# A change to a kernel

A Trainium2 kernel in raw Bass. Each change is traced through the code before it is run; then its result is given, and at the end why.

## The inputs

From the reference program:

~~~python
kernel_name = 'mk_xattn_ffn_d4_seqx_r8_913e8e'
~~~

The reference program's inputs, by name, type and shape:

~~~text
x: float32 [8, 256, 128]
ctx_1024: float32 [8, 64, 128]
L0_xattn_Wq: float32 [128, 128]
L0_xattn_Wkv: float32 [128, 16]
L0_xattn_Wo: float32 [128, 128]
L0_ffn_norm_g: float32 [128]
L0_ffn_norm_b: float32 [128]
L0_ffn_slot_g: float32 [128]
L0_ffn_slot_b: float32 [128]
L0_ffn_scale: float32 [1]
L0_ffn_slot_embeds: float32 [16, 64, 128]
L0_ffn_Wg: float32 [16, 128, 256]
L0_ffn_bg: float32 [16, 256]
L0_ffn_Wu: float32 [16, 128, 256]
L0_ffn_bu: float32 [16, 256]
L0_ffn_Wd: float32 [16, 256, 128]
L0_ffn_bd: float32 [16, 128]
L1_xattn_w_sim: float32 [384]
L1_xattn_b_sim: float32 [1]
L1_xattn_W_qv: float32 [512, 128]
L1_xattn_b_qv: float32 [128]
L1_ffn_gate_w: float32 [64, 128]
L1_ffn_gate_bias: float32 [64]
L1_ffn_Wg: float32 [64, 88, 128]
L1_ffn_Wu: float32 [64, 88, 128]
L1_ffn_Wd: float32 [64, 128, 88]
L1_ffn_Sg: float32 [176, 128]
L1_ffn_Su: float32 [176, 128]
L1_ffn_Sd: float32 [128, 176]
L2_xattn_Wq_w: float32 [128, 128]
L2_xattn_Wq_b: float32 [128]
L2_xattn_Wk_w: float32 [128, 128]
L2_xattn_Wk_b: float32 [128]
L2_xattn_Wv_w: float32 [128, 128]
L2_xattn_Wv_b: float32 [128]
L2_ffn_router_w: float32 [8, 128]
L2_ffn_w1: float32 [128, 1536]
L2_ffn_w2: float32 [1536, 128]
L3_xattn_Wk: float32 [128, 128]
L3_xattn_Wv: float32 [128, 128]
L3_xattn_bv: float32 [128]
L3_xattn_Wq: float32 [128, 128]
L3_xattn_bq: float32 [128]
L3_xattn_Wo: float32 [128, 128]
L3_xattn_bo: float32 [128]
L3_ffn_w1: float32 [512, 128]
L3_ffn_conv_w: float32 [512, 1, 3]
L3_ffn_conv_b: float32 [512]
L3_ffn_w2: float32 [128, 512]
~~~

## The kernel

This version passes the check below. Parts that the changes do not touch are left out, as marked.

~~~python
from contextlib import ExitStack
import concourse.bass as bass
from concourse import mybir
ALU = mybir.AluOpType
ACT = mybir.ActivationFunctionType
AX = mybir.AxisListType
F32 = mybir.dt.float32
BF16 = mybir.dt.bfloat16
F32R = mybir.dt.float32r
P = 128
B, N, D = 8, 256, 128
C = 64
T = B * N
NT = T // P
TB = N // P
NG = NT // 4
H0, HD = 16, D // 16
E0, S0, F0 = 16, 64, 256
ES = E0 * S0
# ... lines 20 to 26 left out
E2 = 8
# ... lines 28 to 31 left out
EPS = 1e-5
MAGIC = 1.5 * 2.0 ** 23
# ... lines 34 to 39 left out
STEPS0 = 2 * E0
def build_program(nc, A, out):
    with ExitStack() as ctx:
# ... lines 43 to 46 left out
        psum = ctx.enter_context(nc.psum_tensor("psum", [P, 8, 512], F32))
        X = sb("X", [P, NT, D])
        xn = sb("xn", [P, NT, D])
        xnT = sb("xnT", [P, T])
# ... lines 51 to 58 left out
        mv = sb("mv", [P, NT, 2])
        veps = sb("veps", [P, NT])
# ... lines 61 to 73 left out
        w1f = seT[:, 0:HID3]
        w2f = seT[:, HID3:2 * HID3].rearrange("p (c o) -> p c o", c=NC3)
        slot_gs = sb("slot_gs", [P, 2])
        ebias = sb("ebias", [P, E0, 5])
# ... lines 78 to 86 left out
        rw2 = sb("rw2", [P, E2])
# ... lines 88 to 126 left out
        def bank(k):
            return psum[:, k, :]
# ... lines 129 to 148 left out
        slotsT = carve(E0, B, S0)
# ... lines 150 to 221 left out
        pr2 = carve(NT, E2)
        best2 = carve(NT, 8)
        rest2 = carve(NT, E2)
        cw2 = carve(NT, E2)
        rs2 = carve(2, NT)
        cpk = carve(NT, 3 * E2, dt=BF16)
        cT = carve(T, dt=BF16)
# ... lines 229 to 247 left out
        w2q = carve(NC3, D, dt=BF16)
        convB = carve(4, HID3)
        taken[0] = 20000
        w3f = carve(3, HID3)
# ... lines 252 to 267 left out
        w2_in = sem("w2_in")
# ... lines 269 to 272 left out
        xh_hi = sem("xh_hi")
        xh_lo = sem("xh_lo")
# ... lines 275 to 282 left out
        x_done = sem("x_done")
        ln_var = sem("ln_var")
        ln_rstd = sem("ln_rstd")
        ln_xn = sem("ln_xn")
# ... lines 287 to 351 left out
        rl_mm = sem("rl_mm")
        rl_sig = sem("rl_sig")
        rw_done = sem("rw_done")
        rw_tp = sem("rw_tp")
        rw_sb = sem("rw_sb")
# ... lines 357 to 383 left out
        wq_done = sem("wq_done")
# ... lines 385 to 391 left out
        w3_made = sem("w3_made")
# ... lines 393 to 412 left out
        def norm_half(q, half):
            return xall[:, half, 512 * q:512 * q + 512]
# ... lines 415 to 443 left out
        REST = ["wqv", "gw1", "sgT", "suT", "sdT", "wq2", "wk2", "wv2", "rw2", "wq3", "wk3", "wv3", "wo3", "w1f", "w2f"]
        @block.sync
        def _(sp):
# ... lines 447 to 464 left out
            for dst, name in ((wqv, "wqv"), (gw1, "gw1"), (sgT, "sgT"), (suT, "suT"), (sdT, "sdT"), (wq2, "wq2"), (wk2, "wk2"),
                              (wv2, "wv2"), (rw2, "rw2"), (wq3, "wq3"), (wk3, "wk3"), (wv3, "wv3"), (wo3, "wo3")):
# ... lines 467 to 478 left out
            sp.dma_start(w1f, A["w1f"]).then_inc(w_rest, 16)
            sp.dma_start(w2f, A["w2f"]).then_inc(w_rest, 16)
            with sp.Fori(1, E0 // 2 - 1) as i:
# ... lines 482 to 485 left out
            load_edn(E0 - 1, 1, STEPS0 - 4)
            sp.wait_ge(x_done, 2 * NT)
# ... lines 488 to 498 left out
            sp.dma_start(w2all, A["w2"]).then_inc(w2_in, 16)
# ... lines 500 to 505 left out
            sp.wait_ge(x_done, 4 * NT)
            sp.wait_ge(w2_in, 16)
            sp.dma_start(convB, A["conv"].partition_broadcast(P)).then_inc(w2_in, 16)
            ot = out.rearrange("(t p) d -> p t d", p=P)
            for g in range(NG):
                sp.wait_ge(x_done, 7 * NT + 4 * g + 4)
# ... lines 512 to 514 left out
        def _(pool):
            step = [0]
            def then(ins):
                step[0] += 1
                ins.then_inc(pool_step, 1)
                pool.wait_ge(pool_step, step[0])
            pool.memset(neghalf[:, :], -0.5)
            pool.memset(epst[:, :], EPS)
# ... lines 523 to 525 left out
            pool.affine_select(out=ident[:, :], in_=ident[:, :], compare_op=ALU.not_equal, fill=1.0, base=0,
# ... lines 527 to 530 left out
                                    pattern=[[-HD, H0]], channel_multiplier=1))
            then(pool.affine_select(out=headmask[:, :], in_=headmask[:, :], compare_op=ALU.is_ge, fill=0.0, base=HD - 1,
                                    pattern=[[HD, H0]], channel_multiplier=-1))
            then(pool.tensor_tensor(rowmask[:, :], headmask[:, 0:H0 // 2], headmask[:, H0 // 2:H0], ALU.add))
            pool.memset(vstrip, 0.0)
            then(pool.memset(ostrip, 0.0))
            for par in range(2):
                for r in range(2):
                    at = 16 * par + HD * r
                    last = pool.memset(ostrip[C * r:C * r + C, par, at:at + HD], 1.0)
            last.then_inc(consts, 1)
            pool.wait_ge(consts, 2)
            pool.tensor_copy(identb[:, :], ident[:, :])
# ... lines 544 to 549 stand in the diff
                    if g >= 1 and not applied_behind(L, g - 1):
                        pool.wait_ge(ln_xn, NG * L + g)
                    if L == 1:
                        pool.wait_ge(ln_tp, g + 1)
                    then(pool.tensor_tensor(xn[:, s, :], X[:, s, :], wide(mv[:, s, 0:1], 4, D), ALU.subtract))
                    pool.tensor_tensor(xn[:, s, :], xn[:, s, :], wide(rstd[:, s].unsqueeze(2), 4, D), ALU.mult).then_inc(ln_xn, 1)
            def gate_up0_low(n, k, f):
                pool.wait_ge(wgu_hi, n + 1)
                pool.tensor_tensor(wgu_pair(f, 1), egu_part(k, f), wgu_pair(f, 0).bitcast(F32), ALU.subtract).then_inc(wgu_lo, 1)
            def experts0_low():
                gate_up0_low(0, 0, 0)
                def shifted(b, j):
                    if j == 0:
                        pool.wait_ge(row_sb, b + 1)
                    part = logit_part(b, 2 * j, 2)
                    pool.tensor_tensor(part, part, wide(shift_row(b).unsqueeze(1), 2, N), ALU.subtract).then_inc(pt_shifted, 1)
# ... lines 566 to 575 left out
                with pool.Fori(2, E0 // 2 - 1) as i:
                    expert_pair(i)
                expert_pair(E0 // 2 - 1, True)
                for j in range(4):
                    shifted(B - 1, j)
            def gate_up1_low(c, slot):
                pool.wait_ge(wgu_hi, c + 1 + STEPS0)
                pool.tensor_tensor(wgu[:, slot, 1, :], w1gu(slot), wgu[:, slot, 0, :].bitcast(F32), ALU.subtract).then_inc(wgu_lo, 1)
            def down1_low(c, slot):
                pool.wait_ge(wdn_hi, c + 1)
                pool.tensor_tensor(wdn[:, slot, 1, :], w1dn(slot), wdn[:, slot, 0, :].bitcast(F32), ALU.subtract).then_inc(wdn_lo, 1)
            def hidden1_low(n, s):
                pool.wait_ge(hh_hi, n + 1)
                pool.tensor_tensor(hh[:, s % 4, 1, :], h1[:, s % 2, :], hh[:, s % 4, 0, :].bitcast(F32), ALU.subtract).then_inc(hh_lo, 1)
            def experts1_low():
                gate_up1_low(0, 0)
                down1_low(0, 0)
                for m in range(2 * NG):
                    pool.wait_ge(sil_s, m + 1)
                    pool.tensor_tensor(uS[0:I1, m, :], uS[0:I1, m, :], silS[0:I1, m, :], ALU.mult).then_inc(hs_done, 1)
                for q in range(NG):
                    r = slice(4 * q, 4 * q + 4)
                    pool.wait_ge(rw_done, q + 1)
                    pool.tensor_copy(rw[:, r, 1, :], rw[:, r, 0, :]).then_inc(rw_twice, 1)
                for g in range(NG):
                    pool.wait_ge(sd_sb, g + 1)
                    r = slice(4 * g, 4 * g + 4)
                    pool.tensor_tensor(X[:, r, :], X[:, r, :], oT[:, 512 * g:512 * g + 512].rearrange("p (t d) -> p t d", t=4), ALU.add)
# ... lines 604 to 610 left out
                            hidden1_low(j * (4 * RG) + (s - 1), s - 1)
                        if s % 4 == 3 and weights:
                            down1_low(j * RG + ahead, ahead % 2)
                chunk_group(0)
                with pool.Fori(1, NC1 // RG - 1) as j:
                    chunk_group(j)
                chunk_group(NC1 // RG - 1, True)
                hidden1_low(UNITS1 - 1, UNITS1 - 1)
            def hidden2_low(n):
                pool.wait_ge(hh_hi, DONE1 + n + 1)
                pool.tensor_tensor(hh[:, n % 4, 1, :], h2[:, n % 2, :], hh[:, n % 4, 0, :].bitcast(F32), ALU.subtract).then_inc(hh_lo, 1)
            def w2_low(part):
# ... lines 623 to 628 stand in the diff
            def quantised_norm():
                def scaled(g):
                    s = slice(4 * g, 4 * g + 4)
                    pool.wait_ge(qi_done, 2 * g + 1)
                    pool.tensor_tensor(qa[:, s, :], xn[:, s, :], wide(qs3[:, s].unsqueeze(2), 4, D), ALU.mult).then_inc(ln_rstd, 1)
# ... lines 634 to 639 stand in the diff
                        scaled(0)
                    pool.tensor_tensor(xn[:, s, :], xn[:, s, :], wide(rstd[:, s].unsqueeze(2), 4, D), ALU.mult).then_inc(ln_xn, 1)
                    if g >= 2:
                        scaled(g - 1)
                scaled(NG - 1)
            for L in range(LAYERS):
                if L == 7:
                    pool.wait_ge(x_done, NT * 6)
                    edges = xpad[:, :, :].rearrange("p h (b n) -> p h b n", b=B)
                    pool.memset(edges[:, :, :, 0:1].bitcast(F32), 0.0)
                    pool.memset(edges[:, :, :, N + 1:N + 2].bitcast(F32), 0.0)
                    pool.memset(share.bitcast(F32), 1.0 / 32.0).then_inc(pool_made, 1)
                    quantised_norm()
                    continue
                if L == 0:
                    def keys(b):
                        pool.tensor_tensor(kbd[:, b], wide(krep[:, b * C:(b + 1) * C].unsqueeze(1), H0 // 2, C),
                                           wide(rowmask[:, :].unsqueeze(2), H0 // 2, C), ALU.mult).then_inc(kbd_done[1], 1)
# ... lines 658 to 669 left out
                    then(pool.tensor_tensor(slot_n, slot_raw, wide(smv[:, :, 0:1], ES // P, D), ALU.subtract))
                    pool.tensor_tensor(slot_n, slot_n, wide(srstd[:, 1, :].unsqueeze(2), ES // P, D), ALU.mult).then_inc(se_n, 1)
# ... lines 672 to 675 left out
                if L == 1:
                    for k in range(4 * B):
                        pool.wait_ge(brec_done, k + 1)
                        pool.tensor_tensor(qb[:, k % 4], qb[:, k % 4], wide(recB[:, k % 4].unsqueeze(2), 2, N), ALU.mult)\
# ... lines 680 to 683 left out
                    pool.wait_ge(xh_lo, E0)
                    pool.memset(eo[:, :, :, D:D + 1], 1.0).then_inc(pool_made, 1)
                if L == 2:
                    then(pool.memset(sel1, 0.0))
                    per_expert = sel1.rearrange("p a (e i) -> p (a e) i", i=8)
                    then(pool.affine_select(out=per_expert, in_=per_expert, compare_op=ALU.not_equal, fill=1.0, base=0,
                                            pattern=[[-1, E1], [0, 8]], channel_multiplier=1))
                    pool.affine_select(out=per_expert, in_=per_expert, compare_op=ALU.not_equal, fill=1.0, base=-E1,
                                       pattern=[[-1, E1], [0, 8]], channel_multiplier=1).then_inc(pool_made, 1)
                    pool.wait_ge(bt_norm, 1)
                    pool.tensor_tensor(X[:, :, :], X[:, :, :], wide(rows[:, ROW["qv1_b"], :].unsqueeze(1), NT, D), ALU.add)\
                        .then_inc(xbias_done, 1)
                if L == 3:
                    experts1_low()
                if L == 4:
                    pool.wait_ge(x_done, NT * L)
                    then(pool.memset(sel2, 0.0))
                    per_expert = sel2.rearrange("p g (e i) -> p (g e) i", i=P // 4)
                    for part in range(3):
                        last = pool.affine_select(out=per_expert, in_=per_expert, compare_op=ALU.not_equal, fill=1.0, base=-E2 * part,
                                                  pattern=[[-1, E2], [0, P // 4]], channel_multiplier=1)
                        if part < 2:
                            then(last)
# ... lines 707 to 714 stand in the diff
                        pool.wait_ge(w3_hi, k + 1)
                        pool.tensor_tensor(hh[:, k, 1, :], w3f[:, k, :], hh[:, k, 0, :].bitcast(F32), ALU.subtract).then_inc(w3_lo, 1)
        @block.scalar
        def _(act):
            def copy(dst, src):
                return act.activation(dst, src, ACT.Copy)
            def load_table(func):
                act.activation(unused[:, :], epst[:, 0:1], func)
            def ln_evac_group(L, g):
                act.wait_ge(ln_tp, NG * L + g + 1)
                dst = xnT[:, 512 * g:512 * g + 512]
                if L == 1:
# ... lines 727 to 736 left out
            def token_rows(g):
                act.wait_ge(ln_tp, g + 1)
                copy(xnT[:, 512 * g:512 * g + 512], bank(4)).then_inc(ln_xnT, 1)
# ... lines 740 to 850 left out
            with act.Fori(2, E0 // 2 - 1) as i:
                expert_pair(i)
            expert_pair(E0 // 2 - 1, True)
            load_table(ACT.Exp)
            eo_evac(E0 - 2, 0, E0 // 2 - 1)
            eo_evac(E0 - 1, 1)
            combine_exp(0)
            eo_low(E0 // 2 - 2)
            eo_low(E0 // 2 - 1)
# ... lines 860 to 890 left out
            for g in range(NG):
                r = slice(512 * g, 512 * g + 512)
                act.wait_ge(ln_tp, NG * 3 + g + 1)
                copy(xnT[:, r], bank(LN_BANKS[3][g])).then_inc(ln_xnT, 1)
                copy(norm_half(g, 0), bank(LN_BANKS[3][g])).then_inc(xh_hi, 1)
            act.wait_ge(x_done, 3 * NT)
            for hf in range(2):
                act.wait_ge(rl_mm, hf + 1)
                act.activation(sc1[:, 8 * hf:8 * hf + 8, :], bank(hf).rearrange("p (t e) -> p t e", e=E1), ACT.Sigmoid).then_inc(rl_sig, 1)
# ... lines 900 to 919 left out
            gate_up1_high(0, 0, 8 * E0 + 16)
            down1_high(0, 0, 8 * E0 + 16)
# ... lines 922 to 932 left out
            for q in range(NG):
                act.wait_ge(rw_tp, q + 1)
# ... lines 935 to 938 left out
            def chunk_group1(j, last=False):
                for s in range(4 * RG):
# ... lines 941 to 946 left out
                    if s % 4 == 0 and weights:
                        gate_up1_high(j * RG + ahead, ahead % 2, j * (8 * RG) + (8 * E0 + 16 * (ahead // 2) + 16))
                    if s % 4 == 2 and weights:
                        down1_high(j * RG + ahead, ahead % 2, j * (8 * RG) + (8 * E0 + 16 * (ahead // 2) + 16))
# ... lines 951 to 964 left out
            def w2_high(part):
                c = slice(NC2 // 4 * part, NC2 // 4 * (part + 1))
# ... lines 967 to 975 left out
            act.wait_ge(w2_in, 16)
# ... lines 977 to 993 left out
            load_table(ACT.Sigmoid)
            act.wait_ge(qk2_mm, 4)
            act.activation(v3T.rearrange("p b (r j) -> p b r j", r=2), twice(bank(5)), ACT.Identity,
                           bias=cols[:, COL["v3_b"]:COL["v3_b"] + 1]).then_inc(qk2_sb, 1)
            act.wait_ge(qk2_mm, 5)
            copy(kq3, bank(4)).then_inc(qk2_sb, 1)
            for hf in range(2):
                act.wait_ge(v2_mm, 3 + hf)
                copy(vo3[:, B // 2 * hf:B // 2 * (hf + 1), :].rearrange("p b d -> p (b d)"), bank(5 - hf)).then_inc(v2_sb, 1)
            load_table(ACT.Sigmoid)
            for g in range(NG):
                r = slice(512 * g, 512 * g + 512)
# ... lines 1006 to 1022 stand in the diff
            for n in range(UNITS2 - 1):
                hidden2_high(n)
            for q in range(NG):
                if q == 1:
                    hidden2_high(UNITS2 - 1)
                act.wait_ge(down_done, DONE1 + UNITS2 - NG + q + 1)
                copy(o2T[:, 512 * q:512 * q + 512], bank(4 + q)).then_inc(o2_sb, 1)
            act.wait_ge(w3_made, 1)
            for k in range(3):
                copy(hh[:, k, 0, :], w3f[:, k, :]).then_inc(w3_hi, 1)
            copy(cbias, convB[0:C, 3, :]).then_inc(w3_hi, 1)
            load_table(ACT.Exp)
# ... lines 1035 to 1083 left out
        def _(dve):
            step = [0]
            def then(ins):
                step[0] += 1
                ins.then_inc(dve_step, 1)
                dve.wait_ge(dve_step, step[0])
            def ln_stats(L, g):
                ts = range(4 * g, 4 * g + 4)
                if L == 0:
                    dve.wait_ge(x_in[g], 16)
                if L > 0:
                    dve.wait_ge(x_done, NT * (L - 1) + 4 * g + 4)
                for t in ts:
                    last = dve.bn_stats(stats[:, t, :], X[:, t, :])
# ... lines 1098 to 1103 stand in the diff
                    dve.tensor_scalar(veps[:, s], mv[:, s, 1], 1.0 + EPS, EPS * EPS, ALU.mult, ALU.add).then_inc(ln_var, 1)
                else:
                    dve.tensor_scalar(veps[:, s], mv[:, s, 1], EPS, None, ALU.add).then_inc(ln_var, 1)
            def ln_apply(L, g):
                dve.wait_ge(ln_rstd, NG * L + g + 1)
                if g >= 1 and applied_behind(L, g - 1):
                    dve.wait_ge(ln_xn, NG * L + g)
                for t in range(4 * g, 4 * g + 4):
                    last = dve.tensor_scalar(xn[:, t, :], X[:, t, :], mv[:, t, 0:1], rstd[:, t:t + 1], ALU.subtract, ALU.mult)
                last.then_inc(ln_xn, 1)
            def norm_behind(L, t):
                if L == 7 and t == NT - 1:
# ... lines 1116 to 1128 left out
                if t == NT - 1 and L == 3:
                    norm_low(3, 0)
                    norm_low(3, 1)
                if t == NT - 1 and L != 1:
                    ln_apply(L, NG - 1)
            def norm_low(L, g):
                dve.wait_ge(xh_hi, E0 + NG * (L // 2 - 1) + g + 1)
                dve.tensor_tensor(norm_half(g, 1), bank(LN_BANKS[L][g]), norm_half(g, 0).bitcast(F32), ALU.subtract).then_inc(xh_lo, 1)
            def output_groups(L, base):
                for g in range(NG):
                    r = slice(4 * g, 4 * g + 4)
                    dve.wait_ge(ffn_tp, base + g + 1)
                    dve.tensor_tensor(X[:, r, :], bank(g).rearrange("p (t d) -> p t d", t=4), X[:, r, :], ALU.add).then_inc(x_done, 4)
# ... lines 1142 to 1144 left out
            def token_scales(g):
                r = slice(4 * g, 4 * g + 4)
                dve.wait_ge(ln_xn, NG * 7 + g + 1)
                then(dve.tensor_reduce(am3[:, r], xn[:, r, :], AX.X, ALU.max, apply_absolute_value=True))
                then(dve.tensor_scalar(am3[:, r], am3[:, r], 1e-5, None, ALU.max))
                dve.tensor_scalar(rs3[:, r], am3[:, r], 1.0 / 127.0, None, ALU.mult)
                then(dve.reciprocal(qs3[:, r], am3[:, r]))
                dve.tensor_scalar(qs3[:, r], qs3[:, r], 127.0, None, ALU.mult).then_inc(qi_done, 1)
            def token_integers(g):
                r = slice(4 * g, 4 * g + 4)
                dve.wait_ge(ln_rstd, NG * 7 + g + 1)
                then(dve.tensor_scalar(qa[:, r, :], qa[:, r, :], MAGIC, MAGIC + 127.0, ALU.add, ALU.min))
                dve.tensor_scalar(qa[:, r, :], qa[:, r, :], MAGIC - 128.0, MAGIC, ALU.max, ALU.subtract).then_inc(qi_done, 1)
            def token_low(g):
                dve.wait_ge(xq_hi, g + 1)
                dve.tensor_tensor(padded(1, g), bank(2 + g % 2).rearrange("p (b n) -> p b n", b=2), padded(0, g).bitcast(F32), ALU.subtract)\
                    .then_inc(xq_lo, 1)
            def slot_stats():
# ... lines 1163 to 1169 left out
                dve.tensor_scalar(srstd[:, 0, :], smv[:, :, 1], EPS, None, ALU.add).then_inc(se_var, 1)
                dve.tensor_scalar(slot_gs[:, :], cols[:, COL["slot_g"]:COL["slot_g"] + 2], scal[:, 0:1], None, ALU.mult).then_inc(se_n, 1)
# ... lines 1172 to 1175 left out
            dve.tensor_tensor(kbd[:, 0], wide(krep[:, 0:C].unsqueeze(1), H0 // 2, C),
                              wide(rowmask[:, :].unsqueeze(2), H0 // 2, C), ALU.mult).then_inc(kbd_done[0], 1)
            ln_stats(0, 1)
            def bmax(k):
# ... lines 1180 to 1182 left out
                for c in range(2):
                    last = dve.tensor_tensor_reduce(
                        out=logit_part(k // 4, 2 * (k % 4) + c, 1).rearrange("p a n -> p (a n)"), in0=psum[:, k % 3, N * c:N * c + N],
                        in1=wide(zero[:, :], N), scale=-1.0, scalar=3.0e38, op0=ALU.add, op1=ALU.min,
                        accum_out=nmB[:, k % 4, c:c + 1])
                last.then_inc(bmax_done, 1)
            for t in range(NT + 3):
                if t < NT:
# ... lines 1191 to 1195 left out
                    dve.tensor_tensor(simS[:, t % 2], sim, wide(mx0[:, t % 2, :].unsqueeze(2), H0, C), ALU.subtract).then_inc(sim_used, 1)
# ... lines 1197 to 1200 left out
                if 2 <= t <= NT + 1:
# ... lines 1202 to 1204 left out
                    dve.tensor_tensor(y0T[:, u % 2, :], psum[:, 6, 0:P], rden0, ALU.mult).then_inc(y_ready, 1)
                if t >= 3:
                    u = t - 3
                    dve.wait_ge(out_ready, u + 1)
                    dve.tensor_tensor(X[:, u, :], X[:, u, :], psum[:, 7, 0:D], ALU.add).then_inc(x_done, 1)
# ... lines 1210 to 1234 left out
            def slot_halves(e, k):
# ... lines 1236 to 1238 left out
                r = slice(512 * k, 512 * k + 512)
                dve.tensor_copy(xall[:, 0, r], slots_e).then_inc(xh_hi, 1)
                dve.wait_ge(xh_hi, e + 1)
                dve.tensor_tensor(xall[:, 1, r], slots_e, xall[:, 0, r].bitcast(F32), ALU.subtract).then_inc(xh_lo, 1)
            def hidden0(n, e, f):
# ... lines 1244 to 1247 left out
                dve.scalar_tensor_tensor(h0[:, f, :], bank(2 + f), ebias[:, bass.ds(e, 1), 2 + f:3 + f].rearrange("p a b -> p (a b)"),
                                         gel[:, f, :], ALU.add, ALU.mult).then_inc(h0_done, 1)
# ... lines 1250 to 1280 left out
            with dve.Fori(2, E0 // 2 - 1) as i:
                expert_pair(i)
            expert_pair(E0 // 2 - 1, True)
            eo_high(E0 // 2 - 2)
            eo_high(E0 // 2 - 1)
            both = (w1f[:, :], w2f[:, :, :].rearrange("p c o -> p (c o)"))
            def weight_sums():
                dve.wait_ge(w_rest, 16 * (len(REST) + 1))
                for k in range(2):
                    last = dve.tensor_reduce(wsum[:, k:k + 1], both[k], AX.X, ALU.add, apply_absolute_value=True)
                last.then_inc(wsum_done, 1)
            def weight_scales():
                dve.wait_ge(wsum_mm, 1)
                then(dve.tensor_scalar(wm, psum[:, 1, 0:2], 1.0 / (D * HID3), 1e-5, ALU.mult, ALU.max))
                dve.reciprocal(wr, wm).then_inc(wq_done, 1)
            def integer_weights(part):
                k = part % 2
                if part < 2:
                    dve.wait_ge(wq_done, 1)
                    dve.tensor_scalar(both[k], both[k], wr[:, k:k + 1], MAGIC, ALU.mult, ALU.add).then_inc(wq_done, 1)
                elif part < 4:
                    dve.wait_ge(wq_done, k + 2)
                    dve.tensor_scalar(both[k], both[k], MAGIC + 1.0, MAGIC - 1.0, ALU.min, ALU.max).then_inc(wq_done, 1)
# ... lines 1304 to 1316 stand in the diff
                dve.wait_ge(comb_ready, t + 1)
                then(dve.reciprocal(rinvA[:, t:t + 1], psum[:, 2 + t % 4, D:D + 1]))
                dve.scalar_tensor_tensor(X[:, t, :], psum[:, 2 + t % 4, 0:D], rinvA[:, t:t + 1], X[:, t, :], ALU.mult, ALU.add)\
                    .then_inc(x_done, 1)
                norm_behind(2, t)
                if t == 1:
                    dve.wait_ge(w_rest, 16 * (len(REST) + 1))
                    dve.tensor_scalar(cw, ctxT[:, :], cols[:, COL["w_sim3"]:COL["w_sim3"] + 1], cols[:, COL["w_sim1"]:COL["w_sim1"] + 1],
                                      ALU.mult, ALU.add).then_inc(cw_done, 1)
                if t == 11:
                    weight_scales()
            for hf in range(2):
                r = slice(8 * hf, 8 * hf + 8)
# ... lines 1330 to 1334 left out
                dve.tensor_tensor(s1[:, r, :], sim, wide(mx1[:, r].unsqueeze(2), 8, C), ALU.subtract).then_inc(sim_sub, 1)
            for hf in range(2):
                r = slice(8 * hf, 8 * hf + 8)
                dve.wait_ge(sim_exp, hf + 1)
                then(dve.tensor_reduce(den1[:, r], e1[:, r, :], AX.X, ALU.add))
                then(dve.reciprocal(rden1[:, r], den1[:, r]))
                dve.tensor_tensor(e1n[:, r, :], e1[:, r, :], wide(rden1[:, r].unsqueeze(2), 8, C), ALU.mult).then_inc(e1_norm, 1)
# ... lines 1342 to 1346 left out
            dve.tensor_scalar(btn[0:B, :], bt[0:B, :], bsm[0:B, 2:3], None, ALU.mult).then_inc(bt_norm, 1)
            for g in range(NG):
                dve.wait_ge(hq_sb, g + 1)
                dve.tensor_tensor(hq_part(xhT, g), hq_part(hqT, g), hq_part(xnT, g), ALU.mult).then_inc(xh_done, 1)
            def folded(b):
                if b == 0:
                    dve.wait_ge(hc_sb, 1)
                dve.scalar_tensor_tensor(wfold[:, b, :], wqv[:, 3, :], hcT[:, b:b + 1], wqv[:, 0, :], ALU.mult, ALU.add).then_inc(wfold_done, 1)
# ... lines 1355 to 1357 left out
            for t in range(NT):
                dve.wait_ge(qv_ready, t + 1)
                dve.tensor_tensor(X[:, t, :], psum[:, QV_BANKS[t % 4], 0:D], X[:, t, :], ALU.add).then_inc(x_done, 1)
# ... lines 1361 to 1363 left out
            def routing():
                for hf in range(2):
                    r = slice(8 * hf, 8 * hf + 8)
                    dve.wait_ge(rl_sig, hf + 1)
                    last = dve.tensor_tensor(sfc[:, r, :], sc1[:, r, :], wide(gbias[:, :].unsqueeze(1), 8, E1), ALU.add)
# ... lines 1369 to 1376 left out
                for k in (2, 1):
                    x0, x1, y = slice(at, at + k), slice(at + k, at + 2 * k), slice(at + 2 * k, at + 3 * k)
# ... lines 1379 to 1383 left out
                then(dve.tensor_tensor(gs.rearrange("p t g -> p (t g)"), hi[:, :, at], lo[:, :, at], ALU.add))
# ... lines 1385 to 1387 left out
                then(dve.memset(topg[:, :, 4:8], 3.0e38))
                for t in range(NT):
                    last = dve.match_replace(gkeep[:, t, :], topg[:, t, :], gs[:, t, :], -3.0e38)
                then(last)
                then(dve.scalar_tensor_tensor(t1.rearrange("p t (g j) -> p (t g) j", j=8),
                                              wide(gkeep.rearrange("p t g -> p (t g)").unsqueeze(2), NT * G1, 8), -3.0e38,
                                              sfc.rearrange("p t (g j) -> p (t g) j", j=8), ALU.is_equal, ALU.mult))
# ... lines 1395 to 1397 left out
                for t in range(NT):
                    last = dve.match_replace(t2[:, t, :], top8[:, t, :], t1[:, t, :], -3.0e38)
                then(last)
                then(dve.scalar_tensor_tensor(t3, t2, -3.0e38, sc1, ALU.is_equal, ALU.mult))
                then(dve.tensor_reduce(rsum1[:, 0, :], t3, AX.X, ALU.add))
                then(dve.tensor_scalar(rsum1[:, 0, :], rsum1[:, 0, :], 1e-20, 0.4, ALU.add, ALU.mult))
                then(dve.reciprocal(rsum1[:, 1, :], rsum1[:, 0, :]))
                for q in range(NG):
                    r = slice(4 * q, 4 * q + 4)
                    dve.tensor_tensor(rw[:, r, 0, :], t3[:, r, :], wide(rsum1[:, 1, r].unsqueeze(2), 4, E1), ALU.mult).then_inc(rw_done, 1)
            norm_low(3, 2)
            norm_low(3, 3)
            routing()
            for q in range(NG):
                r = slice(512 * q, 512 * q + 512)
                dve.wait_ge(rwr_hi, q + 1)
                dve.tensor_tensor(rwr[E1:P, r], psum[E1:P, 4 + q, :], rwr[E1:P, r].bitcast(F32), ALU.subtract).then_inc(rwr_lo, 1)
# ... lines 1415 to 1418 left out
            def hidden1(n, s):
                k, own = s % 2, slice(512 * (s % 4), 512 * (s % 4) + 512)
                dve.wait_ge(up_ready, n + 1)
                dve.wait_ge(nl_done, n + 1)
                dve.tensor_tensor(bank(2 + k), bank(2 + k), sil[:, k, :], ALU.mult).then_inc(prod_done, 1)
# ... lines 1424 to 1427 left out
                dve.tensor_tensor(h1[:, k, :], bank(2 + k), rwb[:, s // 4, own], ALU.mult).then_inc(hid_done, 1)
# ... lines 1429 to 1438 left out
            def softmax(n, hf):
                r = slice(8 * hf, 8 * hf + 8)
# ... lines 1441 to 1443 left out
                dve.tensor_tensor(s2[:, r, :], sim, wide(mx2[:, r].unsqueeze(2), 8, C), ALU.subtract).then_inc(sim_sub, 1)
            def denominators(n, hf):
                r = slice(8 * hf, 8 * hf + 8)
                dve.wait_ge(sim_exp, 2 * n + hf + 3)
                then(dve.tensor_reduce(den2[:, r], e2[:, r, :], AX.X, ALU.add))
                then(dve.reciprocal(rden2[:, r], den2[:, r]))
            def attended(n, L):
                softmax(n, 0)
                denominators(n, 0)
                for t in range(NT):
                    if t == 4:
                        softmax(n, 1)
                    if t == 8:
                        denominators(n, 1)
                    dve.wait_ge(av2_ready, n * NT + t + 1)
                    dve.scalar_tensor_tensor(X[:, t, :], psum[:, ATTENDED[n] + t % 4, 0:D], rden2[:, t:t + 1], X[:, t, :], ALU.mult, ALU.add)\
# ... lines 1460 to 1478 stand in the diff
            then(dve.tensor_copy(cpk[:, :, 0:E2], cw2))
            then(dve.tensor_tensor(cw2, cw2, cpk[:, :, 0:E2], ALU.subtract))
# ... lines 1481 to 1487 stand in the diff
            for k in range(2):
                dve.wait_ge(rb_sb[k], 2 * RG + 4)
            def weighted2(n):
                dve.wait_ge(up_ready, DONE1 + n + 1)
                if n >= 3:
                    dve.wait_ge(hid_done, DONE1 + n - 2)
                q = n % NG
                dve.scalar_tensor_tensor(v2w[:, n % 3, :], bank(q), 0.0, cB[:, 0 if n < 4 * NG else 1, 512 * q:512 * q + 512], ALU.max, ALU.mult)\
                    .then_inc(prod_done, 1)
            def hidden2(n):
                dve.wait_ge(prod_done, DONE1 + n + 1)
                if n >= 2:
                    dve.wait_ge(hh_hi, DONE1 + n - 1)
                    dve.wait_ge(hh_lo, DONE1 + n - 1)
                dve.scalar_tensor_tensor(h2[:, n % 2, :], bank(n % NG), 0.0, v2w[:, n % 3, :], ALU.max, ALU.mult).then_inc(hid_done, 1)
# ... lines 1503 to 1509 left out
            dve.tensor_tensor(cbias[C // 2:C], convB[C // 2:C, 3, :], cbias[C // 2:C].bitcast(F32), ALU.subtract).then_inc(cb_lo, 1)
            attended(1, 7)
            def quant_scale(q):
                r = slice(2 * q, 2 * q + 2)
# ... lines 1514 to 1517 left out
                dve.tensor_scalar(rs4[:, r], am4[:, r], wm[:, 1:2], 1.0 / 127.0, ALU.mult, ALU.mult)
                dve.tensor_scalar(qs4[:, r], qs4[:, r], 127.0, None, ALU.mult).then_inc(qs4_done, 1)
            def integers(q):
                dve.wait_ge(ga_done, q + 1)
                then(dve.tensor_scalar(ga[:, q % 2], ga[:, q % 2], MAGIC, MAGIC + 127.0, ALU.add, ALU.min))
                if q >= 2:
                    dve.wait_ge(gi_tp, q - 1)
                dve.tensor_scalar(gi[:, q % 2].rearrange("p c n -> p (c n)"), ga[:, q % 2].rearrange("p t n -> p (t n)"),
                                  MAGIC - 128.0, MAGIC, ALU.max, ALU.subtract).then_inc(gi_done, 1)
            def outputs3(q):
                dve.wait_ge(l2_ready, q + 1)
                for k in range(2):
                    t = 2 * q + k
                    dve.scalar_tensor_tensor(X[:, t, :], psum[:, 7, P * k:P * k + P], rs4[:, t:t + 1], X[:, t, :], ALU.mult, ALU.add)\
                        .then_inc(x_done, 1)
# ... lines 1533 to 1546 left out
        def _(pe):
            def mm(dst, lhsT, rhs, start=True, stop=True):
                return pe.matmul(dst, lhsT=lhsT, rhs=rhs, start=start, stop=stop)
# ... lines 1550 to 1553 left out
            def busy(k, n):
                for _ in range(n):
                    mm(psum[:, k, 0:P], ident[:, :], ident[:, :])
            def ln_transpose(L, g):
                if L == 6:
                    busy(4, 7 if g == 1 else 3 if g else 15)
                pe.wait_ge(ln_xn, NG * L + g + 1)
# ... lines 1561 to 1567 left out
                if L == 3 and g == 2:
                    pe.wait_ge(x_done, 2 * NT + NT)
                if L == 3 and g == 3:
                    pe.wait_ge(ln_xnT, NG * L + 1)
                    pe.wait_ge(xh_lo, 1 + E0)
# ... lines 1573 to 1578 left out
            def token_rows(g):
                pe.wait_ge(ln_xn, g + 1)
# ... lines 1581 to 1583 left out
            def queries(g):
                pe.wait_ge(ln_xnT, g + 1)
                mm(bank(4), wq0[:, :], xnT[:, 512 * g:512 * g + 512]).then_inc(q_mm, 1)
            def similarities(t):
# ... lines 1588 to 1592 left out
                for r in range(2):
                    own = slice(C * r, C * r + C)
# ... lines 1595 to 1600 left out
            def values(u):
# ... lines 1602 to 1607 left out
                for k, w in enumerate((vstrip[:, b], ostrip)):
                    for par in range(2):
                        for j in range(4):
                            own, at = slice(32 * j, 32 * j + 32), P * (2 * j + par)
                            last = mm(psum[own, 6, P * k:P * k + P], w[:, par, :], simET[:, u % 2, at:at + P], par == 0, par == 1)
                last.then_inc(av_ready, 1)
            def outputs0(u):
# ... lines 1615 to 1617 left out
                if u >= 1:
                    pe.wait_ge(x_done, u)
                mm(psum[:, 7, 0:D], y0T[:, u % 2, :], wo0[:, :]).then_inc(out_ready, 1)
            def logits_slots(k):
# ... lines 1622 to 1625 left out
                for c in range(2):
                    ch = 2 * j + c
                    last = mm(psum[:, k % 3, N * c:N * c + N], seT[:, P * ch:P * ch + P], xnT[:, N * b:N * b + N])
# ... lines 1629 to 1696 left out
            def slots_part(b, hf, a):
                if a == 0:
# ... lines 1699 to 1701 left out
                    else:
                        pe.wait_ge(x_done, NT)
# ... lines 1704 to 1719 left out
            def gate_up0(n, k, f):
                slots_e = slice(512 * k, 512 * k + 512)
# ... lines 1722 to 1747 left out
            def outputs_T(c):
                pe.wait_ge(eo_sb, c * 2 + 2)
                if not isinstance(c, int) or c < E0 // 2 - 1:
# ... lines 1751 to 1757 left out
            def expert_pair(i):
                for k in range(2):
                    pe.wait_ge(xh_lo, i * 2 + (k + 1))
# ... lines 1761 to 1774 left out
            with pe.Fori(2, E0 // 2) as i:
                expert_pair(i)
            down0(STEPS0 - 2, 1, 0, 8 * E0, E0 - 2)
            down0(STEPS0 - 1, 1, 1, 8 * E0)
            outputs_T(E0 // 2 - 1)
            def sim_rows(q):
# ... lines 1781 to 1784 left out
                if q == 1:
                    pe.wait_ge(wq_done, 1)
                for r in range(2):
                    last = mm(psum[C * r:C * r + C, q % 2, 0:N], cw[:, P * q + C * r:P * q + C * r + C],
                              xnT[:, 512 * q + N * r:512 * q + N * r + N])
                last.then_inc(simT_mm, 1)
            pe.wait_ge(pool_made, 1)
            for t in range(NT):
                b = t // TB
                pe.wait_ge(eo_tok[b // 4], E0 // 2)
                pe.wait_ge(pt_sb, t + 1)
                if t >= 4:
                    pe.wait_ge(x_done, NT + t - 3)
# ... lines 1798 to 1823 left out
            pe.wait_ge(x_done, NT + 14)
# ... lines 1825 to 1827 left out
            busy(6, 9)
# ... lines 1829 to 1832 left out
            busy(6, 9)
# ... lines 1834 to 1837 left out
            for u in range(NT // 2):
                if u % 4 == 0:
                    busy(6, 3)
# ... lines 1841 to 1849 left out
            def attended(b):
                q, r = b // 2, b % 2
                pe.wait_ge(aT_sb, q // 2 + 1)
                own = slice(C * r, C * r + C)
# ... lines 1854 to 1864 left out
            def features(t):
# ... lines 1866 to 1868 left out
                if t >= 4:
                    pe.wait_ge(x_done, 2 * NT + t - 3)
# ... lines 1871 to 1874 left out
            for t in range(NT):
# ... lines 1876 to 1878 left out
                mm(psum[:, QV_BANKS[t % 4], 0:D], xnT[:, P * t:P * t + P], wfold[:, t // TB, :], False, True).then_inc(qv_ready, 1)
            for g in range(NG + 1):
                if g < NG:
                    ln_transpose(3, g)
                if g >= 1:
                    pe.wait_ge(ln_xnT, 3 * NG + g)
                    for t in range(4 * g - 4, 4 * g):
                        last = mm(psum[:, t // 8, E1 * (t % 8):E1 * (t % 8) + E1], xnT[:, P * t:P * t + P], gw1[:, :])
                    if g % 2 == 0:
                        last.then_inc(rl_mm, 1)
            pe.wait_ge(x_done, 3 * NT)
            def shared_gate_up(m):
# ... lines 1891 to 1893 left out
                mm(psum[0:I1, 3 + c, :], sgT[:, I1 * c:I1 * c + I1], xnT[:, 512 * g:512 * g + 512])
                mm(psum[0:I1, 5 + c, :], suT[:, I1 * c:I1 * c + I1], xnT[:, 512 * g:512 * g + 512]).then_inc(sg_ready, 1)
            def gate_up1(n, s, slot):
# ... lines 1897 to 1899 left out
                product(bank(k), lambda h: wgu[:, slot, h, 0:P], lambda h: norm_half(q, h)).then_inc(gate_ready, 1)
                if later(n, 2):
                    pe.wait_ge(hid_done, n - 1)
                product(bank(2 + k), lambda h: wgu[:, slot, h, P:2 * P], lambda h: norm_half(q, h)).then_inc(up_ready, 1)
# ... lines 1904 to 1917 left out
            def routing_rows():
                pe.wait_ge(sd_sb, NG)
                for q in range(NG):
# ... lines 1921 to 1923 left out
                    last.then_inc(rw_tp, 1)
# ... lines 1925 to 1946 left out
            for m in range(2 * NG):
                if m == 0:
                    pe.wait_ge(xh_lo, NG + E0)
# ... lines 1950 to 1952 left out
            pe.wait_ge(rl_sig, 2)
# ... lines 1954 to 1972 left out
            def scores(n, L, hf, kq):
                for t in range(8 * hf, 8 * hf + 8):
                    pe.wait_ge(ln_xnT, NG * L + t // 4 + 1)
                    b, at = t // TB, C * (t % 8)
                    last = mm(psum[:, SCORES[n] + hf, at:at + C], xnT[:, P * t:P * t + P], kq[:, C * b:C * b + C], False, t % 8 == 7)
# ... lines 1978 to 1994 left out
            def attend(n, L, t, vals):
                b, own = t // TB, slice(C * (t % TB), C * (t % TB) + C)
# ... lines 1997 to 1999 left out
                if t >= 4:
                    pe.wait_ge(x_done, L * NT + t - 3)
                mm(psum[:, ATTENDED[n] + t % 4, 0:D], e2T[own, P * b:P * b + P], vals[own, b, :]).then_inc(av2_ready, 1)
            mm(bank(4), wk2[:, :], ctxT[:, :]).then_inc(qk2_mm, 1)
            busy(7, 3)
# ... lines 2005 to 2026 left out
            pairs_T(0, 1)
            mm(bank(5), wv3[:, :], ctxT[:, :]).then_inc(qk2_mm, 1)
            for t in range(8, NT):
                attend(0, 4, t, v2)
                if t == 11:
                    pe.wait_ge(qk2_sb, 3)
                    mm(bank(4), wq3[:, :], k3T).then_inc(qk2_mm, 1)
            for hf in range(2):
                pe.wait_ge(qk2_sb, 4 + hf)
                values(hf, 5 - hf, None, "o3_b")
            for g in range(NG + 1):
                if g < NG:
# ... lines 2039 to 2048 stand in the diff
                if n in (0, UNITS2 // 2):
                    pe.wait_ge(wgu_lo, STEPS0 + NC1 + 1 + n // (UNITS2 // 2))
                if n >= 4:
                    pe.wait_ge(hid_done, DONE1 + n - 3)
                else:
# ... lines 2054 to 2060 stand in the diff
                pe.wait_ge(hh_hi, DONE1 + n + 1)
                mm(bank(4 + q), w2part(1, c, 1), hh[:, n % 4, 0, :], c == 0, False)
                mm(bank(4 + q), w2part(0, c, 1), hh[:, n % 4, 0, :], False, False)
                pe.wait_ge(hh_lo, DONE1 + n + 1)
                mm(bank(4 + q), w2part(0, c, 1), hh[:, n % 4, 1, :], False, c == NC2 - 1).then_inc(down_done, 1)
            def combine_rows2():
                pe.wait_ge(rw_done, NG + 1)
                for q in range(2):
                    half = bank(4 + q).bitcast(BF16)
                    for j in range(8):
                        last = pe.transpose(half[0:3 * E2, P * j:P * j + P], cpk[:, 8 * q + j, :], identb[:, :])
                    last.then_inc(rw_tp, 1)
                busy(6, 6)
                pe.wait_ge(pool_made, 3)
                pe.wait_ge(rw_sb, 2)
                for k in range(2 * NG):
# ... lines 2077 to 2079 left out
                    mm(bank(4 + q), sel2[0:3 * E2, e, :], cT[0:3 * E2, 512 * q:512 * q + 512]).then_inc(rb_mm, 1)
                for q in range(2):
                    pe.wait_ge(rb_sb[q], 2 * RG + 4)
                busy(7, 12)
# ... lines 2084 to 2144 left out
            def output3(q):
                pe.wait_ge(gi_sb, q + 1)
                if q:
                    pe.wait_ge(x_done, 7 * NT + 2 * q)
                for k in range(2):
                    for c in range(NC3):
                        last = mm(psum[:, 7, P * k:P * k + P], giT[:, q % 2, NC3 * k + c, :], w2q[:, c, :], c == 0, c == NC3 - 1)
                last.then_inc(l2_ready, 1)
            busy(0, 4)
            tokens_T(0)
            busy(0, 5)
# ... lines 2156 to 2158 left out
            for turn in range(PAIRS + 2):
                if turn == 1:
                    pe.wait_ge(x_done, 7 * NT)
# ... lines 2162 to 2171 left out
def kernel(**inputs):
# ... lines 2173 to 2186 left out
    edn = v["L0_ffn_Wd"].reshape(E0, 2, P, D).transpose(0, 2, 1, 3).reshape(E0, P, 2 * D)
# ... lines 2188 to 2197 left out
    laid = {
# ... lines 2199 to 2225 left out
        "rw2": v["L2_ffn_router_w"].T,
# ... lines 2227 to 2230 left out
        "w1f": v["L3_ffn_w1"].T,
        "w2f": v["L3_ffn_w2"].T.reshape(NC3, P, D).transpose(1, 0, 2),
# ... lines 2233 to 2243 left out
~~~

## The check

Each version is built for the chip and then run in the instruction-level simulator with its race detector on. The run must end, and the outputs must be finite and agree with the reference within bounds. A version can fail by a data race, a semaphore race, a deadlock, NaN or inf, wrong values, a read of memory that it has not written, or a refusal by the build. The simulator fills memory that was never written with NaN and refuses most reads of bytes that still belong to an earlier tile.

## Change 1, to the kernel above

~~~diff
--- before.py
+++ after.py
@@ -544,6 +544,8 @@
             def ln_power(L, g):
                 s = slice(4 * g, 4 * g + 4)
                 pool.wait_ge(ln_var, NG * L + g + 1)
+                if L == 5:
+                    then(pool.tensor_scalar(veps[:, s], mv[:, s, 1], EPS, None, ALU.add))
                 pool.tensor_tensor(rstd[:, s], veps[:, s], neghalf[:, s], ALU.pow).then_inc(ln_rstd, 1)
                 if applied_behind(L, g):
                     pool.wait_ge(ln_rstd, NG * L + g + 1)
@@ -623,6 +625,14 @@
                 c = slice(NC2 // 2 * part, NC2 // 2 * (part + 1))
                 pool.wait_ge(wgu_hi, STEPS0 + NC1 + 1 + part)
                 pool.tensor_tensor(w2r[:, 1, c], w2all[:, c], w2r[:, 0, c].bitcast(F32), ALU.subtract).then_inc(wgu_lo, 1)
+            def layer3_weights():
+                both = (w1f, w2f.rearrange("p c o -> p (c o)"))
+                pool.wait_ge(w2_in, 32)
+                pool.wait_ge(wq_done, 6)
+                for k in range(3):
+                    last = pool.tensor_tensor(w3f[:, k, :], both[0], convB[:, k, :], ALU.mult)
+                last.then_inc(w3_made, 1)
+                pool.tensor_scalar(w2q.rearrange("p c o -> p (c o)"), both[1], MAGIC, None, ALU.subtract)
             def experts2_low():
                 for n in range(UNITS2):
                     hidden2_low(n)
@@ -634,6 +644,7 @@
                 for g in range(NG):
                     s = slice(4 * g, 4 * g + 4)
                     pool.wait_ge(ln_var, NG * 7 + g + 1)
+                    then(pool.tensor_scalar(veps[:, s], mv[:, s, 1], EPS, None, ALU.add))
                     then(pool.tensor_tensor(rstd[:, s], veps[:, s], neghalf[:, s], ALU.pow))
                     then(pool.tensor_tensor(xn[:, s, :], X[:, s, :], wide(mv[:, s, 0:1], 4, D), ALU.subtract))
                     if g == 1:
@@ -707,8 +718,14 @@
                     last.then_inc(pool_made, 1)
                     w2_low(0)
                 if L == 5:
+                    pool.wait_ge(ln_xn, NG * 5 + NG)
+                    for g in range(NG):
+                        r = slice(512 * g, 512 * g + 512)
+                        pool.wait_ge(xh_hi, E0 + NG + g + 1)
+                        pool.tensor_tensor(norm_half(g, 1), xnT[:, r], norm_half(g, 0).bitcast(F32), ALU.subtract).then_inc(xh_lo, 1)
                     pool.wait_ge(rw_done, NG + 1)
                     w2_low(1)
+                    layer3_weights()
                     experts2_low()
                 if L == 6:
                     for k in range(3):
@@ -1006,17 +1023,17 @@
                 act.wait_ge(ln_tp, NG * 5 + g + 1)
                 copy(xnT[:, r], bank(LN_BANKS[5][g])).then_inc(ln_xnT, 1)
                 copy(norm_half(g, 0), bank(LN_BANKS[5][g])).then_inc(xh_hi, 1)
-            act.wait_ge(x_done, 5 * NT)
-            act.wait_ge(rl_mm, 3)
-            act.activation(pr2, psum[:, 0, 256:256 + NT * E2].rearrange("p (t e) -> p t e", e=E2), ACT.Sigmoid).then_inc(rl_sig, 1)
+                if g >= 2:
+                    act.wait_ge(rl_mm, g + 1)
+                    act.activation(pr2[:, 8 * (g - 2):8 * (g - 2) + 8, :], psum[:, g - 2, 256:256 + 8 * E2].rearrange("p (t e) -> p t e", e=E2),
+                                   ACT.Sigmoid).then_inc(rl_sig, 1)
             def hidden2_high(n):
                 act.wait_ge(hid_done, DONE1 + n + 1)
                 if n >= 4:
                     act.wait_ge(down_done, DONE1 + n - 3)
                 copy(hh[:, n % 4, 0, :], h2[:, n % 2, :]).then_inc(hh_hi, 1)
-            for q in range(2):
-                act.wait_ge(rw_tp, NG + q + 1)
-                copy(cT[0:3 * E2, 1024 * q:1024 * q + 1024], bank(4 + q).bitcast(BF16)[0:3 * E2, :]).then_inc(rw_sb, 1)
+            act.wait_ge(rw_tp, NG + 1)
+            copy(cT[0:3 * E2, 0:1024], bank(4).bitcast(BF16)[0:3 * E2, :]).then_inc(rw_sb, 1)
             for k in range(4):
                 act.wait_ge(rb_mm, NG * RG + 2 * k + 1)
                 copy(cB[:, k // 2, 1024 * (k % 2):1024 * (k % 2) + 512], bank(4 + 2 * (k % 2))).then_inc(rb_sb[0], 1)
@@ -1098,6 +1115,9 @@
                 then(last)
                 for t in ts:
                     last = dve.bn_aggr(mv[:, t, :], stats[:, t, :])
+                if L in (5, 7):
+                    last.then_inc(ln_var, 1)
+                    return
                 then(last)
                 s = slice(4 * g, 4 * g + 4)
                 if L == 1:
@@ -1304,13 +1324,6 @@
                 elif part == 4:
                     dve.wait_ge(wq_done, 4)
                     dve.tensor_scalar(both[0], both[0], MAGIC, wm[:, 0:1], ALU.subtract, ALU.mult).then_inc(wq_done, 1)
-            def layer3_weights():
-                dve.wait_ge(w2_in, 32)
-                dve.wait_ge(wq_done, 6)
-                for k in range(3):
-                    last = dve.tensor_tensor(w3f[:, k, :], both[0], convB[:, k, :], ALU.mult)
-                last.then_inc(w3_made, 1)
-                dve.tensor_scalar(w2q.rearrange("p c o -> p (c o)"), both[1], MAGIC, None, ALU.subtract).then_inc(wq_done, 1)
             for t in range(NT):
                 if t == NT // 2:
                     weight_sums()
@@ -1460,19 +1473,21 @@
                         .then_inc(x_done, 1)
                     norm_behind(L, t)
             attended(0, 5)
-            for g in range(NG):
-                norm_low(5, g)
-            dve.wait_ge(rl_sig, 3)
-            for t in range(NT):
-                last = dve.max(best2[:, t, :], pr2[:, t, :])
-            then(last)
-            dve.tensor_tensor(rs2[:, 0, :], best2[:, :, 0], best2[:, :, 1], ALU.add)
-            then(dve.memset(best2[:, :, 2:8], 3.0e38))
+            def two_best(hf):
+                ts, r = range(8 * hf, 8 * hf + 8), slice(8 * hf, 8 * hf + 8)
+                dve.wait_ge(rl_sig, 3 + hf)
+                for t in ts:
+                    last = dve.max(best2[:, t, :], pr2[:, t, :])
+                then(last)
+                then(dve.memset(best2[:, r, 2:8], 3.0e38))
+                for t in ts:
+                    last = dve.match_replace(rest2[:, t, :], best2[:, t, :], pr2[:, t, :], -3.0e38)
+                return last
+            two_best(0)
+            then(two_best(1))
+            then(dve.tensor_tensor(rs2[:, 0, :], best2[:, :, 0], best2[:, :, 1], ALU.add))
             dve.tensor_scalar(rs2[:, 0, :], rs2[:, 0, :], 1e-20, None, ALU.add)
-            for t in range(NT):
-                last = dve.match_replace(rest2[:, t, :], best2[:, t, :], pr2[:, t, :], -3.0e38)
-            then(last)
-            dve.tensor_tensor(rest2, pr2, rest2, ALU.not_equal)
+            then(dve.tensor_tensor(rest2, pr2, rest2, ALU.not_equal))
             then(dve.reciprocal(rs2[:, 1, :], rs2[:, 0, :]))
             then(dve.tensor_tensor(cw2, rest2, pr2, ALU.mult))
             then(dve.tensor_tensor(cw2, cw2, wide(rs2[:, 1, :].unsqueeze(2), NT, E2), ALU.mult))
@@ -1481,7 +1496,8 @@
             then(dve.tensor_copy(cpk[:, :, E2:2 * E2], cw2))
             then(dve.tensor_tensor(cw2, cw2, cpk[:, :, E2:2 * E2], ALU.subtract))
             dve.tensor_copy(cpk[:, :, 2 * E2:3 * E2], cw2).then_inc(rw_done, 1)
-            layer3_weights()
+            dve.wait_ge(rw_tp, NG + 2)
+            dve.tensor_copy(cT[0:3 * E2, 1024:2048], bank(5).bitcast(BF16)[0:3 * E2, :]).then_inc(rw_sb, 1)
             for k in range(4):
                 dve.wait_ge(rb_mm, NG * RG + 2 * k + 2)
                 dve.tensor_copy(cB[:, k // 2, 1024 * (k % 2) + 512:1024 * (k % 2) + 1024], bank(5 + 2 * (k % 2))).then_inc(rb_sb[1], 1)
@@ -2039,10 +2055,11 @@
                     ln_transpose(5, g)
                 if g >= 1:
                     pe.wait_ge(ln_xnT, 5 * NG + g)
-                    pe.wait_ge(x_done, 5 * NT - 3)
+                    pe.wait_ge(x_done, 5 * NT - 3 + g // 3)
                     for t in range(4 * g - 4, 4 * g):
-                        last = mm(psum[:, 0, 256 + E2 * t:256 + E2 * t + E2], xnT[:, P * t:P * t + P], rw2[:, :])
-            last.then_inc(rl_mm, 1)
+                        last = mm(psum[:, t // 8, 256 + E2 * (t % 8):256 + E2 * (t % 8) + E2], xnT[:, P * t:P * t + P], rw2[:, :])
+                    if g % 2 == 0:
+                        last.then_inc(rl_mm, 1)
             pe.wait_ge(x_done, 5 * NT)
             def up2(n):
                 c, q = n // NG, n % NG
@@ -2054,7 +2071,7 @@
                     pe.wait_ge(xh_lo, E0 + NG + q + 1)
                 if n == 0:
                     busy(1, 4)
-                    pe.wait_ge(rl_sig, 3)
+                    pe.wait_ge(rl_sig, 4)
                 product(bank(q), lambda h: w2part(h, c, 0), lambda h: norm_half(q, h)).then_inc(up_ready, 1)
             def down2(n):
                 c, q = n // NG, n % NG
~~~

### Trace

1. Hunks in order.
   - Pool `ln_power`: for L == 5, Pool writes `veps` from `mv`.
   - Pool gains `layer3_weights` (`w3f`, `w2q`; waits `w2_in` 32, `wq_done` 6; increments `w3_made`).
   - Pool `quantised_norm` writes `veps`.
   - Pool L == 5 block: computes `norm_half(g, 1)` from `xnT`, increments `xh_lo`, then calls `layer3_weights`.
   - ACT: router sigmoid split in halves, banks 0 and 1, columns 256:320; `x_done` 5·NT wait gone; `cT` copy only for the first half.
   - DVE `ln_stats`: early return for L 5 and 7.
   - DVE `layer3_weights` removed, with its last `wq_done` increment.
   - DVE: `norm_low(5, g)` removed, `two_best` halves, second half of `cT` copied from bank 5.
   - PE: router matmuls in bank `t // 8`, two `rl_mm` increments, `x_done` wait `5 * NT - 3 + g // 3`.
   - PE `up2`: `rl_sig` wait 3 becomes 4.

2. `veps` on Pool. The DVE's `last.then_inc(ln_var, 1)` sits on the last `bn_aggr`; the DVE queue is strict FIFO, and the four writes of `mv` precede the increment. Pool waits `ln_var` at 5·NG + g + 1, writes `veps` inside `then`, and only then runs the pow. For L 7 the same form follows `ln_var` 7·NG + g + 1. The operand `mv[:, s, 1]` is SBUF, legal for Pool. The value, variance plus EPS, equals the old else-branch.

3. Does Pool read `xnT` before ACT wrote it? ACT runs `copy(xnT[:, r], ...)` and then `copy(norm_half(g, 0), ...).then_inc(xh_hi, 1)`. Pool waits `xh_hi` at E0 + NG + g + 1, the number `norm_low(5, g)` used (5 // 2 - 1 = 1). The earlier copy is ahead on the same FIFO engine. The subtraction also no longer needs PSUM, which Pool could not reach. `xh_lo` gets the same four increments; `up2` waits E0 + NG + q + 1, so that count holds. The added `ln_xn` wait for 6·NG is met by the DVE's last `ln_apply`, which needs Pool's `ln_power` only. No cycle shows.

4. `layer3_weights` on Pool: `wq_done` runs 1 (reciprocal), 2 and 3, 4 and 5, then 6 at part 4; waiting 6 covers `both[0]` and `both[1]`. It follows `pool.wait_ge(rw_done, NG + 1)`, so the DVE has finished `cpk`. ACT still waits `w3_made` 1. Value 7 of `wq_done` no longer exists; the printed waits ask for 1 to 6 only. Whether a left-out PE or ACT line asks for 7 cannot be seen. Pool's later `ln_xn` increments in `quantised_norm` follow the `w2q` write in Pool order; the Trainium skill's GPSIMD reference warns that consecutive Pool instructions are no barrier between cores, yet each core's share is in order here and an increment stands for all eight cores.

5. Router counts. `rl_mm` stands at 2 after layer 3. PE raises it to 3 after g = 2 (t 0..7, bank 0) and 4 after g = 4 (t 8..15, bank 1). ACT at g = 2 waits 3, at g = 3 waits 4. PE at g = 2 needs `ln_xnT` 5·NG + 2, given by ACT's g = 1. PE at g = 4 needs 5·NG + 4, given by ACT's g = 3 copy before its wait. No deadlock. `rl_sig` goes 3, 4, and `two_best(hf)` waits 3 + hf.

6. Bank reuse ahead of the router. For g = 1, 2 the wait is 5·NT - 3, so t = 12 is consumed; for g = 3, 4 it is 5·NT - 2, so t = 13 is consumed. With `ATTENDED[0]` 0 these free banks 0 and 1 exactly. The constant is left out; the old wait of 5·NT - 3 for bank 0 agrees with 0.

7. ACT lost `x_done` 5·NT. The first sigmoid writes the first half of `pr2` when `x_done` is only known to be 5·NT - 3. Whether `pr2` shares bytes with the attention buffers lies in the left-out carve lines. The second half needs `rl_mm` 4, which implies all of `ln_xn`.

8. What touches bank 1 after the last router matmul? On ACT: `act.activation(pr2[:, 8:16, :], psum[:, 1, 256:320] ...)`, released by `rl_mm` 4 and announced by `rl_sig` 4. On PE the following work is `pe.wait_ge(x_done, 5 * NT)`, then `up2(0)`: `wgu_lo` at STEPS0 + NC1 + 1 (from `w2_low(0)`, issued in Pool's L == 4 block), `xh_lo` at E0 + NG + 1, then
   `busy(1, 4)`
   `pe.wait_ge(rl_sig, 4)`.
   `busy` is `mm(psum[:, k, 0:P], ident, ident)`, so four matmuls write bank 1, columns 0:128, before the `rl_sig` wait.

9. Is ACT's read ordered by an earlier wait? `x_done` 5·NT comes from the DVE's `attended(0, 5)`, which does not depend on the sigmoid. `wgu_lo` comes from Pool and `w2_high(1)`, before it. `xh_lo` E0 + NG + 1 is Pool's g = 0, which needs `ln_xn` 6·NG and `xh_hi` of g = 0, both ahead of the sigmoid of g = 3. Only `rl_sig` 4 covers the read, and it stands after `busy`. Nothing orders the two.

10. Do disjoint columns save it? Bytes 0 to 511 against 1024 to 1279 of the same 2 KiB bank, all four quadrants. The Trainium skill's PSUM page states that a TensorE write and a ScalarE read in one bank and quadrant collide even at disjoint columns, and must be guarded by bank. Before the change the sigmoid read bank 0 while `busy` used bank 1, so that placement was clean. The second half's move to bank 1 creates the conflict. Both sides start right after the last router matmul, so overlap is also likely in time.

11. Remaining places. `rw_sb`: one increment from ACT (bank 4) and one from the DVE (bank 5); PE waits for the total of 2, so no ambiguity. A bf16 read of PSUM by the DVE is allowed. `two_best`: each half runs max, memset of 2:8, then `match_replace` with `then` between; `then(two_best(1))` covers the earlier half by FIFO, and the sum reads entries 0 and 1, untouched by the memset. The `rs2` chain has a waited instruction between dependents: `tensor_scalar`, then the waited `not_equal`, then the reciprocal.

12. Weighing. Values, counts and the moved Pool work hold on the printed lines. Two unseen matters remain, a wait for `wq_done` 7 and a `pr2` overlap. The printed fault is the unordered bank 1 access between `busy(1, 4)` on PE and the second sigmoid on ACT. It would be met before the later layers, so a PSUM bank conflict is the forecast first failure.

Verdict before the run: it fails with a data race (chance of passing: 14 in 100).

### Result

The version failed with a data race.

~~~text
PsumBankConflict: PSUM bank conflict (core 0): Activation READ(psum) and the earlier PE WRITE(psum) both use PSUM bank 1, partitions 0-31, and nothing orders them: the earlier instruction is PE instruction #3146 and engine Activation is only synchronized with PE instructions through #3142.
Prior Instruction I-7759 :  PE Matmult out=[dt.float32@psum_set+512:[[4096, 128], [1, 128]]] in=[dt.float32@ident_set:[[128, 128], [1, 128]], dt.float32@ident_set:[[128, 128], [1, 128]]] start_tensor_calc=True stop_tensor_calc=True tile_size=(128, 128) tile_position=(0, 0) 
Current Instruction I-2146 : ACT Activation wait:S[rl_mm]>=4 out=[dt.float32@arena_set+64:[[25340, 128], [1, 64]]] in=[dt.float32@psum_set+768:[[4096, 128], [1, 64]], 0, 1, 0] func=ActivationFunctionType.Sigmoid  update:S[rl_sig]++1
~~~

## Trying a fix

Steps 8 to 10 found it. PE #3146, written at `psum_set+512`, fits the fourth matmul of `busy(1, 4)`; the sigmoid read at `psum_set+768` waits only `rl_mm` 4, likely #3142. The repair puts `rl_sig` 4 before `busy`, keeping bank 1 for the second half.

~~~diff
--- before.py
+++ after.py
@@ -2071,6 +2071,6 @@
                     pe.wait_ge(xh_lo, E0 + NG + q + 1)
                 if n == 0:
+                    pe.wait_ge(rl_sig, 4)
                     busy(1, 4)
-                    pe.wait_ge(rl_sig, 4)
                 product(bank(q), lambda h: w2part(h, c, 0), lambda h: norm_half(q, h)).then_inc(up_ready, 1)
             def down2(n):
~~~

The `rl_sig` increment to 4 completes the bank 1 read, so the moved wait orders all four `busy` writes after it. ACT needs only `rl_mm` 4, already issued by PE, so no cycle arises and no count changes. What remains is a second fault behind the first: a left-out wait for `wq_done` 7, an unordered read of `w2q`, or carve overlaps of `pr2` or `w3f`. These weigh moderately. Chance of passing: 77 in 100.

The patched version passed the check.

The pass confirms that putting `rl_sig` 4 ahead of `busy(1, 4)` cures the fault in the check; the patched version was not run on a chip. The repair gives up overlap between the fillers and the second sigmoid. The filler's bank argument is another place to mend; it needs a bank whose last reads are already ordered before the fillers.

## Why change 1 failed

The deciding rule is the PSUM page's: a TensorE write and a ScalarE read must be ordered by bank and quadrant, disjoint columns included. Before the change the one router sigmoid read bank 0, and the fillers wrote another bank. By the same page a chip is harmed when the two overlap: the run ends with error 1004, and the read mostly gets some wrong elements. How often the two would overlap was not measured.

The trace in hindsight. The forecast of the trace was right, and steps 8 to 10 decided it. The column counts hold: bytes 0 to 511 against 1024 to 1279. That the fillers are four and stand before the `rl_sig` wait is read from the code, not from the message.

"Both sides start right after the last router matmul" in step 10 is a guess about timing: PE must first pass `x_done`, `wgu_lo` and `xh_lo`.

Step 6 assumed `ATTENDED[0]` is 0, and steps 4 and 7 left open a wait for `wq_done` 7 and a `pr2` overlap. The patched version keeps those lines and passes, which closes these doubts for the check. No second fault appeared.

To carry over. When a PSUM read is split over a further bank, list every matmul into that bank and the read's quadrants, fillers such as `busy` included, that the reader does not wait for and that is issued before the wait on the reader's semaphore. Disjoint columns do not make such a pair safe, and the same holds for any two of TensorE, ScalarE and VectorE.
